# Deeper input prefetch and reordered Vector-engine work in the routing and shared-expert phase

A Trainium2 kernel in raw Bass, reviewed for correctness before it was run.

## The reference

~~~python
import numpy as np
import jax
import jax.numpy as jnp
def _softmax(x, axis=-1):
    return jax.nn.softmax(x, axis=axis)
def _gelu(x):
    return jax.nn.gelu(x, approximate=True)
def _silu(x):
    return jax.nn.silu(x)
def _sigmoid(x):
    return jax.nn.sigmoid(x)
def _layernorm(x, axis=-1, eps=1e-05):
    m = jnp.mean(x, axis=axis, keepdims=True)
    v = jnp.var(x, axis=axis, keepdims=True)
    return (x - m) / jnp.sqrt(v + eps)
def _scatter_add(tgt, idx, src, axis=0):
    return tgt.at[idx].add(src)
def _segment_sum(src, seg, n):
    return jax.ops.segment_sum(src, seg, n)
kernel_name = 'mk_macaron_d1_jaxref_r4_d79e43'
def setup_inputs(seed: int=0):
    np.random.seed(seed)
    _w = jnp.asarray
    def _L0_attn_setup():
        import jax, jax.numpy as jnp
        import numpy as np
        N_HEAD = 16
        PAGE_SIZE = 64
        ROPE_THETA = 10000.0
        def _rope_tables(T, D, dtype):
            inv = 1.0 / ROPE_THETA ** (np.arange(0, D, 2, dtype=np.float32) / D)
            ang = np.outer(np.arange(T, dtype=np.float32), inv)
            return (jnp.asarray(np.cos(ang), dtype), jnp.asarray(np.sin(ang), dtype))
        def _apply_rope(x, cos, sin):
            x1 = x[..., 0::2]
            x2 = x[..., 1::2]
            c = cos[None, :, None, :]
            s = sin[None, :, None, :]
            out = jnp.stack([x1 * c - x2 * s, x1 * s + x2 * c], axis=-1)
            return out.reshape(x.shape)
        key = jax.random.key(seed)
        ks = jax.random.split(key, 6)
        B, T, E = (2, 512, 256)
        L = E // 2
        sc = lambda fan: 1.0 / np.sqrt(fan)
        return {'x': jax.random.normal(ks[0], (B, T, E), jnp.float32), 'wq': jax.random.normal(ks[1], (E, E), jnp.float32) * sc(E), 'w_down': jax.random.normal(ks[2], (E, L), jnp.float32) * sc(E), 'wk_up': jax.random.normal(ks[3], (L, E), jnp.float32) * sc(L), 'wv_up': jax.random.normal(ks[4], (L, E), jnp.float32) * sc(L), 'wo': jax.random.normal(ks[5], (E, E), jnp.float32) * sc(E)}
    _L0_attn_in = _L0_attn_setup()
    def _L0_ffn_setup():
        import jax, jax.numpy as jnp
        import numpy as np
        E = 64
        K = 6
        CAP = 128
        ROUTE_SCALE = 1.0
        key = jax.random.key(seed)
        ks = jax.random.split(key, 9)
        B, S, D, I = (2, 256, 256, 176)
        SI = 2 * I
        s = 0.02
        return {'x': jax.random.normal(ks[0], (B, S, D), jnp.float32), 'gate_w': jax.random.normal(ks[1], (E, D), jnp.float32) * s, 'gate_b': jnp.zeros((E,), jnp.float32), 'w1': jax.random.normal(ks[2], (E, I, D), jnp.float32) * s, 'w2': jax.random.normal(ks[3], (E, D, I), jnp.float32) * s, 'w3': jax.random.normal(ks[4], (E, I, D), jnp.float32) * s, 'ws1': jax.random.normal(ks[5], (SI, D), jnp.float32) * s, 'ws2': jax.random.normal(ks[6], (D, SI), jnp.float32) * s, 'ws3': jax.random.normal(ks[7], (SI, D), jnp.float32) * s}
    _L0_ffn_in = _L0_ffn_setup()
    _d = {'L0_attn_x': _L0_attn_in['x'], 'L0_attn_wq': _L0_attn_in['wq'], 'L0_attn_w_down': _L0_attn_in['w_down'], 'L0_attn_wk_up': _L0_attn_in['wk_up'], 'L0_attn_wv_up': _L0_attn_in['wv_up'], 'L0_attn_wo': _L0_attn_in['wo'], 'L0_ffn_gate_w': _L0_ffn_in['gate_w'], 'L0_ffn_gate_b': _L0_ffn_in['gate_b'], 'L0_ffn_w1': _L0_ffn_in['w1'], 'L0_ffn_w2': _L0_ffn_in['w2'], 'L0_ffn_w3': _L0_ffn_in['w3'], 'L0_ffn_ws1': _L0_ffn_in['ws1'], 'L0_ffn_ws2': _L0_ffn_in['ws2'], 'L0_ffn_ws3': _L0_ffn_in['ws3']}
    _x0 = _d['L0_attn_x']
    _d['L0_attn_x'] = jax.random.normal(jax.random.fold_in(jax.random.key(seed), 1), (16, 512, 256), dtype=_x0.dtype)
    del _x0
    return _d
def reference(L0_attn_x, L0_attn_wq, L0_attn_w_down, L0_attn_wk_up, L0_attn_wv_up, L0_attn_wo, L0_ffn_gate_w, L0_ffn_gate_b, L0_ffn_w1, L0_ffn_w2, L0_ffn_w3, L0_ffn_ws1, L0_ffn_ws2, L0_ffn_ws3):
    def _L0_attn_ref(x, wq, w_down, wk_up, wv_up, wo):
        import jax, jax.numpy as jnp
        import numpy as np
        N_HEAD = 16
        PAGE_SIZE = 64
        ROPE_THETA = 10000.0
        def _rope_tables(T, D, dtype):
            inv = 1.0 / ROPE_THETA ** (np.arange(0, D, 2, dtype=np.float32) / D)
            ang = np.outer(np.arange(T, dtype=np.float32), inv)
            return (jnp.asarray(np.cos(ang), dtype), jnp.asarray(np.sin(ang), dtype))
        def _apply_rope(x, cos, sin):
            x1 = x[..., 0::2]
            x2 = x[..., 1::2]
            c = cos[None, :, None, :]
            s = sin[None, :, None, :]
            out = jnp.stack([x1 * c - x2 * s, x1 * s + x2 * c], axis=-1)
            return out.reshape(x.shape)
        B, T, E = x.shape
        H = N_HEAD
        D = E // H
        q = (x @ wq).reshape(B, T, H, D)
        lat = x @ w_down
        k = (lat @ wk_up).reshape(B, T, H, D)
        v = (lat @ wv_up).reshape(B, T, H, D)
        cos, sin = _rope_tables(T, D, x.dtype)
        q = _apply_rope(q, cos, sin)
        k = _apply_rope(k, cos, sin)
        scale = 1.0 / jnp.sqrt(jnp.asarray(D, x.dtype))
        scores = jnp.einsum('bqhd,bkhd->bhqk', q, k) * scale
        pages = jnp.arange(T) // PAGE_SIZE
        allowed = pages[None, :] <= pages[:, None]
        scores = jnp.where(allowed[None, None], scores, jnp.finfo(scores.dtype).min)
        attn = jax.nn.softmax(scores, axis=-1)
        out = jnp.einsum('bhqk,bkhd->bqhd', attn, v).reshape(B, T, E)
        return out @ wo
    def _L0_ffn_ref(x, gate_w, gate_b, w1, w2, w3, ws1, ws2, ws3):
        import jax, jax.numpy as jnp
        import numpy as np
        E = 64
        K = 6
        CAP = 128
        ROUTE_SCALE = 1.0
        shape = x.shape
        D = shape[-1]
        xf = x.reshape(-1, D)
        T = xf.shape[0]
        scores = jax.nn.softmax(xf @ gate_w.T, axis=-1)
        _, idx = jax.lax.top_k(scores + gate_b, K)
        weights = jnp.take_along_axis(scores, idx, axis=1) * ROUTE_SCALE
        flat_e = idx.reshape(-1)
        order = jnp.argsort(flat_e)
        se = flat_e[order]
        counts = jnp.bincount(flat_e, length=E)
        starts = jnp.cumsum(counts) - counts
        pos = jnp.arange(T * K) - starts[se]
        tok = order // K
        xb = jnp.zeros((E, CAP, D), xf.dtype).at[se, pos].set(xf[tok], mode='drop')
        h = jax.nn.silu(jnp.einsum('ecd,eid->eci', xb, w1)) * jnp.einsum('ecd,eid->eci', xb, w3)
        yb = jnp.einsum('eci,edi->ecd', h, w2)
        valid = (pos < CAP).astype(xf.dtype)
        contrib = yb[se, jnp.minimum(pos, CAP - 1)]
        wf = weights.reshape(-1)[order] * valid
        y = jnp.zeros_like(xf).at[tok].add(contrib * wf[:, None])
        z = jax.nn.silu(xf @ ws1.T) * (xf @ ws3.T) @ ws2.T
        return (y + z).reshape(shape)
    x = L0_attn_x
    x = x + 0.5 * _L0_ffn_ref(_layernorm(x, axis=-1), L0_ffn_gate_w, L0_ffn_gate_b, L0_ffn_w1, L0_ffn_w2, L0_ffn_w3, L0_ffn_ws1, L0_ffn_ws2, L0_ffn_ws3)
    x = x + _L0_attn_ref(_layernorm(x, axis=-1), L0_attn_wq, L0_attn_w_down, L0_attn_wk_up, L0_attn_wv_up, L0_attn_wo)
    x = x + 0.5 * _L0_ffn_ref(_layernorm(x, axis=-1), L0_ffn_gate_w, L0_ffn_gate_b, L0_ffn_w1, L0_ffn_w2, L0_ffn_w3, L0_ffn_ws1, L0_ffn_ws2, L0_ffn_ws3)
    return x
_drawn_inputs = setup_inputs
def setup_inputs(seed=0):
    import zlib
    import numpy as np
    out = dict(_drawn_inputs(seed))
    spreads = {'L0_ffn_gate_b': (0.0, 0.8)}
    factors = {'L0_ffn_gate_w': 8.0,
     'L0_ffn_w1': 8.0,
     'L0_ffn_w2': 8.0,
     'L0_ffn_w3': 8.0,
     'L0_ffn_ws1': 2.898,
     'L0_ffn_ws2': 2.871,
     'L0_ffn_ws3': 2.868}
    for name, (base, spread) in spreads.items():
        noise = np.random.default_rng([zlib.crc32(name.encode()), seed]).standard_normal(out[name].shape)
        drawn = base * np.exp(spread * noise) if base else spread * noise
        out[name] = jnp.asarray(drawn.astype(out[name].dtype))
    for name, factor in factors.items():
        out[name] = (out[name] * factor).astype(out[name].dtype)
    return out
~~~

## The kernel before

This version passed the check below.

Parts that the change does not touch are left out, as marked.

~~~python
import concourse.bass as bass
from concourse import mybir
from contextlib import ExitStack
F32 = mybir.dt.float32
BF16 = mybir.dt.bfloat16
I32 = mybir.dt.int32
U32 = mybir.dt.uint32
ALU = mybir.AluOpType
ACT = mybir.ActivationFunctionType
AX = mybir.AxisListType
P = 128
B, T, D = 16, 512, 256
TOK = B * T
NT = T // P
DC = D // P
E, K, CAP = 64, 6, 128
I = 176
IH = I // 2
SI = 2 * I
SJ = [128, 128, SI - 256]
ROW = D + E
DUMMY = TOK
H, HD = 16, 16
EPS = 1e-5
RING = 2
def token_stats(nc, dve, x, stats, mv):
# ... lines 27 to 29 left out
    for t in range(NT):
        last = nc.vector.bn_aggr(mv[:, t, :], stats[:, t, :])
    return last
def token_scales(nc, pool, mv, rstd, shift, w):
    nc.gpsimd.tensor_tensor(rstd[:], mv[:, :, 1], w.eps[:], ALU.add)
    nc.gpsimd.tensor_tensor(shift[:], mv[:, :, 0], w.minus_one[:], ALU.mult)
    pool.drain()
    nc.gpsimd.tensor_tensor(rstd[:], rstd[:], w.minus_half[:], ALU.pow)
    pool.drain()
    return nc.gpsimd.tensor_tensor(shift[:], shift[:], rstd[:], ALU.mult)
def token_normalise(nc, x, rstd, shift, xn):
    for t in range(NT):
        last = nc.scalar.activation(xn[:, t, 0:D], x[:, t, :], ACT.Identity, bias=shift[:, t:t + 1],
                                    scale=rstd[:, t:t + 1])
    return last
def wait_count(eng, semaphore, count):
    if not isinstance(count, int) or count > 0:
        eng.wait_ge(semaphore, count)
def route_and_share(nc, w, dram, src, acc, tag):
    N = B
    with ExitStack() as ctx:
        def sb(name, shape, dt=F32):
            return ctx.enter_context(nc.sbuf_tensor(f"{tag}_{name}", shape, dt))
        def ps(name, shape, dt=F32):
            return ctx.enter_context(nc.psum_tensor(f"{tag}_{name}", shape, dt))
        def sem(name):
            return ctx.enter_context(nc.semaphore(f"{tag}_{name}"))
        ws1T, ws3T = sb("ws1T", [P, DC, SI]), sb("ws3T", [P, DC, SI])
        ws2T = sb("ws2T", [P, 3, D])
        x = [sb(f"x{u}", [P, NT, D]) for u in range(2)]
        row = [sb(f"row{u}", [P, NT, ROW]) for u in range(2)]
        stats = sb("stats", [P, NT, 6])
        mv = sb("mv", [P, NT, 2])
        rstd = sb("rstd", [P, NT])
        shift = sb("shift", [P, NT])
        xnT = sb("xnT", [P, DC, T])
        gmax = sb("gmax", [P, NT])
        shifted = sb("shifted", [P, NT, E])
        expd = sb("expd", [P, NT, E])
        gsum = sb("gsum", [P, NT])
        grec = sb("grec", [P, NT])
        biased = sb("biased", [P, NT, E])
        top = sb("top", [P, NT, 8])
        topi = sb("topi", [P, NT, 8], U32)
# ... lines 74 to 91 left out
        zero = sb("zero", [P, P], BF16)
        p_turn = ps("p_turn", [P, T])
        p_gate = ps("p_gate", [P, 2, NT, E])
        p_table = ps("p_table", [P, T])
        p_up = [[ps(f"p_up{n}{g}", [P, T]) for g in range(2)] for n in range(RING)]
        p_z = ps("p_z", [P, 2, D])
        x_loaded = [sem(f"x_loaded{u}") for u in range(2)]
        acc_stored = [sem(f"acc_stored{u}") for u in range(2)]
        rows_stored = [sem(f"rows_stored{u}") for u in range(2)]
        shared_loaded = sem("shared_loaded")
        stats_ready = sem("stats_ready")
        scales_ready = sem("scales_ready")
        xn_ready = sem("xn_ready")
        turned = sem("turned")
        xnT_ready = sem("xnT_ready")
# ... lines 107 to 116 left out
        silu_ready = sem("silu_ready")
        hidden_ready = sem("hidden_ready")
        z_ready = sem("z_ready")
        acc_ready = sem("acc_ready")
        setup_done = sem("setup_done")
        def loop(eng, chunk):
            for u in range(2):
                chunk(u, 0, u, False)
            with eng.Fori(1, N // 2 - 1) as i:
                for u in range(2):
                    chunk(2 * i + u, i, u, False)
            chunk(N - 2, N // 2 - 1, 0, False)
            chunk(N - 1, N // 2 - 1, 1, True)
        with nc.Block() as block:
            @block.sync
            def _(sp):
                sp.dma_start(x[0][:], src[0]).then_inc(x_loaded[0], 16)
                sp.dma_start(ws1T[:], dram.ws1T).then_inc(shared_loaded, 16)
                sp.dma_start(ws3T[:], dram.ws3T).then_inc(shared_loaded, 16)
                for j in range(3):
                    sp.dma_start(ws2T[0:SJ[j], j, :], dram.ws2T[j * P:j * P + SJ[j], :]).then_inc(shared_loaded, 16)
                def chunk(c, i, u, last):
                    if not last:
                        if u == 0:
                            wait_count(sp, acc_stored[1], 16 * i)
                            sp.dma_start(x[1][:], src[c + 1]).then_inc(x_loaded[1], 16)
                        else:
                            sp.wait_ge(acc_stored[0], 16 * i + 16)
                            sp.dma_start(x[0][:], src[c + 1]).then_inc(x_loaded[0], 16)
                    sp.wait_ge(xn_ready, c + 1)
                    sp.wait_ge(probs_ready, c + 1)
                    sp.dma_start(dram.rows_chunks[c], row[u][:]).then_inc(rows_stored[u], 16)
                    sp.wait_ge(acc_ready, 2 * c + 2)
                    sp.dma_start(acc[c], x[u][:]).then_inc(acc_stored[u], 16)
                loop(sp, chunk)
                for u in range(2):
                    sp.wait_ge(acc_stored[u], 8 * N)
                    sp.wait_ge(rows_stored[u], 8 * N)
            @block.gpsimd
            def _(pool):
                def scales(c):
                    wait_count(pool, xn_ready, c)
                    pool.wait_ge(stats_ready, c + 1)
                    token_scales(nc, pool, mv, rstd, shift, w).then_inc(scales_ready, 1)
                scales(0)
                with pool.Fori(1, N) as c:
                    scales(c)
            @block.scalar
            def _(act):
                def evacuate(c):
                    for h in range(DC):
                        act.wait_ge(turned, DC * c + h + 1)
                        nc.scalar.copy(xnT[:, h, :], p_turn[:]).then_inc(xnT_ready, 1)
                def normalise(c, i, u):
                    wait_count(act, rows_stored[u], 16 * i)
                    act.wait_ge(scales_ready, c + 1)
                    token_normalise(nc, x[u], rstd, shift, row[u]).then_inc(xn_ready, 1)
                normalise(0, 0, 0)
                evacuate(0)
                def write_down(c):
                    act.wait_ge(picked_ready, c + 1)
                    wait_count(act, table_added, c)
                    nc.scalar.activation(who[:, :, :, 0, :].rearrange("p t k e -> p (t k) e"),
                                         pick[:].rearrange("p t k e -> p (t k) e"), ACT.Copy, scale=w.lane[:, 0:1])
                    for t in range(NT):
                        ins = nc.scalar.activation(who[:, t, :, 1, :], pick[:, t, :, :], ACT.Copy,
                                                   scale=tile_no[:, t:t + 1])
                    ins.then_inc(who_ready, 1)
                def chunk(c, i, u, last):
                    act.wait_ge(shifted_ready, c + 1)
                    nc.scalar.activation(expd[:], shifted[:], ACT.Exp).then_inc(exp_ready, 1)
                    for j in range(3):
                        n = (u + j) % RING
                        m = SJ[j]
                        act.wait_ge(hidden_ready, 3 * c + j + 1)
                        act.wait_ge(up_ready, 3 * c + j + 1)
                        nc.scalar.activation(silu[n][0:m, :], p_up[n][0][0:m, :], ACT.Silu).then_inc(silu_ready, 1)
                        if j == 0 and not last:
                            normalise(c + 1, i + u, 1 - u)
                    write_down(c)
                    if not last:
                        evacuate(c + 1)
                loop(act, chunk)
            @block.vector
            def _(dve):
                nc.vector.memset(earlier[:], 0.0)
                nc.vector.memset(zero[:], 0.0)
# ... lines 204 to 208 left out
                dve.sem_inc(setup_done, 1)
                def statistics(c, i, u):
                    dve.wait_ge(x_loaded[u], 16 * i + 16)
                    wait_count(dve, scales_ready, c)
                    token_stats(nc, dve, x[u], stats, mv).then_inc(stats_ready, 1)
                def multiply(c, u, j):
                    n = (u + j) % RING
                    m = SJ[j]
                    dve.wait_ge(silu_ready, 3 * c + j + 1)
                    nc.vector.tensor_tensor(hidden[j][0:m, :], silu[n][0:m, :], p_up[n][1][0:m, :],
                                            ALU.mult).then_inc(hidden_ready, 1)
                def slots(c, r):
                    if r == 0:
                        wait_count(dve, table_added, c)
                    for t in range(2 * r, 2 * r + 2):
                        for k in range(K):
                            ins = nc.vector.tensor_scalar(at_slot[:, t, k, :], slot_no[:], rank[:, t, k:k + 1],
                                                          None, ALU.is_equal)
                    ins.then_inc(slots_ready, 1)
                statistics(0, 0, 0)
                def chunk(c, i, u, last):
                    dve.wait_ge(logits_ready, c + 1)
                    nc.vector.tensor_reduce(gmax[:], p_gate[:, 0, :, :], AX.X, ALU.max)
                    dve.drain()
                    nc.vector.tensor_tensor(shifted[:], p_gate[:, 0, :, :],
                                            gmax[:].unsqueeze(2).to_broadcast([P, NT, E]),
                                            ALU.subtract).then_inc(shifted_ready, 1)
                    if not last:
                        statistics(c + 1, i + u, 1 - u)
                    multiply(c, u, 0)
                    dve.wait_ge(exp_ready, c + 1)
                    nc.vector.tensor_reduce(gsum[:], expd[:], AX.X, ALU.add)
                    dve.drain()
                    nc.vector.reciprocal(grec[:], gsum[:])
                    dve.drain()
                    nc.vector.tensor_tensor(row[u][:, :, D:ROW], expd[:],
                                            grec[:].unsqueeze(2).to_broadcast([P, NT, E]),
                                            ALU.mult).then_inc(probs_ready, 1)
                    dve.drain()
                    nc.vector.tensor_tensor(biased[:], row[u][:, :, D:ROW],
                                            w.gate_b[:].unsqueeze(1).to_broadcast([P, NT, E]), ALU.add)
                    dve.drain()
                    for t in range(NT):
                        nc.vector.max(top[:, t, :], biased[:, t, :])
                    dve.drain()
                    for t in range(NT):
                        nc.vector.max_index(topi[:, t, :], top[:, t, :], biased[:, t, :])
                    dve.drain()
                    nc.vector.tensor_copy(topf[:], topi[:, :, 0:K])
                    wait_count(dve, who_ready, c)
                    nc.vector.tensor_tensor(tile_no[:], tile_no[:], w.tiles_per_chunk[:], ALU.add)
                    dve.drain()
                    nc.vector.tensor_tensor(pick[:].rearrange("p t k e -> p (t k) e"),
                                            expert_no[:].unsqueeze(1).to_broadcast([P, NT * K, E]),
                                            topf[:].rearrange("p t k -> p (t k)").unsqueeze(2).to_broadcast([P, NT * K, E]),
                                            ALU.is_equal)
                    dve.drain()
                    nc.vector.tensor_tensor(pairs[:], pick[:, :, 0:3, :], pick[:, :, 3:6, :], ALU.add)
                    dve.drain()
                    nc.vector.tensor_tensor(picked[:], pairs[:, :, 0, :], pairs[:, :, 1, :], ALU.add)
                    dve.drain()
                    nc.vector.tensor_tensor(picked[:], picked[:], pairs[:, :, 2, :], ALU.add).then_inc(picked_ready, 1)
                    multiply(c, u, 1)
                    multiply(c, u, 2)
                    dve.wait_ge(ranks_ready, c + 1)
                    nc.vector.tensor_scalar(capped[:], p_gate[:, 1, :, :], float(2 * CAP - 1), None, ALU.min)
                    dve.drain()
                    nc.vector.tensor_tensor(prod[:], pick[:], capped[:].unsqueeze(2).to_broadcast([P, NT, K, E]), ALU.mult)
                    nc.vector.tensor_reduce(newer[:], picked[:].rearrange("p t e -> p e t"), AX.X, ALU.add)
                    dve.drain()
                    nc.vector.tensor_reduce(rank[:], prod[:], AX.X, ALU.add)
                    nc.vector.tensor_tensor(earlier[:], earlier[:], newer[:], ALU.add)
                    dve.drain()
                    for r in range(2):
                        slots(c, r)
                        dve.wait_ge(z_ready, 2 * c + r + 1)
                        nc.vector.scalar_tensor_tensor(x[u][:, 2 * r:2 * r + 2, :], p_z[:], 0.5,
                                                       x[u][:, 2 * r:2 * r + 2, :], ALU.mult,
                                                       ALU.add).then_inc(acc_ready, 1)
                loop(dve, chunk)
                dve.wait_ge(table_added, N)
                nc.vector.tensor_copy(table[:].rearrange("p a e -> p (a e)"), p_table[:, 0:2 * E])
                dve.drain()
                nc.vector.tensor_scalar(empty[:], table[:, 1, :], 0.0, w.dummy_row[:, 0:1], ALU.is_equal, ALU.mult)
                nc.vector.scalar_tensor_tensor(table[:, 0, :], table[:, 1, :], float(P), table[:, 0, :],
                                               ALU.mult, ALU.add)
                dve.drain()
                nc.vector.scalar_tensor_tensor(w.slot_token[:], table[:, 0, :], float(-P), empty[:],
                                               ALU.add, ALU.add)
            @block.tensor
            def _(pe):
                def turn(c, u, h):
                    pe.wait_ge(xn_ready, c + 1)
                    wait_count(pe, xnT_ready, DC * c + h)
                    for t in range(NT):
                        last = nc.tensor.transpose(p_turn[:, t * P:(t + 1) * P], row[u][:, t, h * P:(h + 1) * P],
                                                   w.ident[:])
                    last.then_inc(turned, 1)
                pe.wait_ge(setup_done, 1)
                pe.wait_ge(shared_loaded, 16 * 5)
                nc.tensor.matmul(p_table[:], zero[:], w.ones_row[:], start=True, stop=True)
                for h in range(DC):
                    turn(0, 0, h)
                def add_to_table(c):
                    pe.wait_ge(slots_ready, 2 * c + 2)
                    pe.wait_ge(who_ready, c + 1)
                    for t in range(NT):
                        for k in range(K):
                            ins = nc.tensor.matmul(p_table[:, 0:2 * E], at_slot[:, t, k, :],
                                                   who[:, t, k, :, :].rearrange("p a e -> p (a e)"),
                                                   start=False, stop=True, skip_group_check=True)
                    ins.then_inc(table_added, 1)
                def chunk(c, i, u, last):
                    pe.wait_ge(xnT_ready, DC * c + DC)
                    wait_count(pe, shifted_ready, c)
                    for t in range(NT):
                        for h in range(DC):
                            ins = nc.tensor.matmul(p_gate[:, 0, t, :], xnT[:, h, t * P:(t + 1) * P], w.gateT[:, h, :],
                                                   start=(h == 0), stop=(h == DC - 1))
                    ins.then_inc(logits_ready, 1)
                    for j in range(3):
# ... lines 330 to 332 left out
                        for g, ws in enumerate((ws1T, ws3T)):
                            for h in range(DC):
                                ins = nc.tensor.matmul(p_up[n][g][0:m, :], ws[:, h, j * P:j * P + m], xnT[:, h, :],
                                                       start=(h == 0), stop=(h == DC - 1))
                        ins.then_inc(up_ready, 1)
                        if j == 1 and not (isinstance(c, int) and c == 0):
                            add_to_table(c - 1)
                    if not last:
                        turn(c + 1, 1 - u, 0)
                    pe.wait_ge(picked_ready, c + 1)
                    for t in range(NT):
                        nc.tensor.matmul(p_gate[:, 1, t, :], w.before[:], picked[:, t, :], start=True, stop=False)
                        for s in range(t):
                            nc.tensor.matmul(p_gate[:, 1, t, :], w.ones[:], picked[:, s, :], start=False, stop=False)
                        ins = nc.tensor.matmul(p_gate[:, 1, t, :], w.ones[:], earlier[:], start=False, stop=True)
                    ins.then_inc(ranks_ready, 1)
                    for r in range(2):
                        pe.wait_ge(hidden_ready, 3 * c + 3 + RING)
                        wait_count(pe, acc_ready, 2 * c + r)
                        for s in range(2):
                            t = 2 * r + s
                            for j in range(3):
                                m = SJ[j]
                                ins = nc.tensor.matmul(p_z[:, s, :], hidden[j][0:m, t * P:(t + 1) * P],
                                                       ws2T[0:m, j, :], start=(j == 0), stop=(j == 2))
                        ins.then_inc(z_ready, 1)
                        if r == 0 and not last:
                            turn(c + 1, 1 - u, 1)
                loop(pe, chunk)
                add_to_table(N - 1)
def experts(nc, w, dram, acc, tag):
    WR = 4
    with ExitStack() as ctx:
        def sb(name, shape, dt=F32):
            return ctx.enter_context(nc.sbuf_tensor(f"{tag}_{name}", shape, dt))
        def ps(name, shape, dt=F32):
            return ctx.enter_context(nc.psum_tensor(f"{tag}_{name}", shape, dt))
        def sem(name):
            return ctx.enter_context(nc.semaphore(f"{tag}_{name}"))
        w13 = [sb(f"w13_{s}", [P, DC, SI]) for s in range(WR)]
        w2 = [sb(f"w2_{s}", [IH, 2, D]) for s in range(WR)]
        got = [sb(f"got{s}", [P, ROW]) for s in range(WR)]
        y = [sb(f"y{s}", [P, D]) for s in range(WR)]
        xT = [sb(f"xT{s}", [P, DC, CAP]) for s in range(2)]
        silu = [sb(f"silu{s}", [IH, 2, CAP]) for s in range(2)]
        hidden = [sb(f"hidden{s}", [IH, 2, CAP]) for s in range(2)]
        weight = sb("weight", [P, WR])
        p_turn = [ps(f"p_turn{s}", [P, DC, CAP]) for s in range(2)]
        p_up = [ps(f"p_up{s}", [P, 4, CAP]) for s in range(2)]
        p_y = [ps(f"p_y{s}", [P, D]) for s in range(2)]
# ... lines 383 to 392 left out
        y_scaled = sem("y_scaled")
        with nc.Block() as block:
            @block.sync
            def _(sp):
# ... lines 397 to 399 left out
                for s in range(WR):
                    load(s, 0, s)
                with sp.Fori(1, E // WR) as q:
                    for s in range(WR):
                        sp.wait_ge(y_ready, WR * q + s - WR + 1)
# ... lines 405 to 430 left out
            def _(act):
# ... lines 432 to 436 left out
                silus(0)
                with act.Fori(1, E // 2) as i:
                    silus(i)
            @block.vector
            def _(dve):
                def bring(e, q, s):
                    dve.wait_ge(turned, e + 1)
                    nc.vector.tensor_copy(xT[s % 2][:], p_turn[s % 2][:]).then_inc(xT_ready, 1)
                def multiply(e, q, s):
                    dve.wait_ge(silu_ready, e + 1)
                    nc.vector.tensor_tensor(hidden[s % 2][:], silu[s % 2][:], p_up[s % 2][0:IH, 2:4, :],
                                            ALU.mult).then_inc(hidden_ready, 1)
                def scale(e, q, s):
                    dve.wait_ge(y_ready, e + 1)
                    dve.wait_ge(y_free, e + 1)
                    nc.vector.tensor_scalar(y[s][:], p_y[s % 2][:], got[s][:, bass.ds(e + D, 1)], 0.5,
                                            ALU.mult, ALU.mult).then_inc(y_scaled, 1)
                pipeline(dve, bring, multiply, scale)
            @block.tensor
            def _(pe):
                def turn(e, q, s):
                    pe.wait_ge(gathered[s], 16 * q + 16)
                    for h in range(DC):
                        ins = nc.tensor.transpose(p_turn[s % 2][:, h, :], got[s][:, h * P:(h + 1) * P], w.ident[:])
                    ins.then_inc(turned, 1)
                def up(e, q, s):
                    pe.wait_ge(weights_loaded[s], 32 * q + 32)
                    pe.wait_ge(xT_ready, e + 1)
                    for g in range(4):
                        for h in range(DC):
                            ins = nc.tensor.matmul(p_up[s % 2][0:IH, g, :], w13[s][:, h, g * IH:(g + 1) * IH],
                                                   xT[s % 2][:, h, :], start=(h == 0), stop=(h == DC - 1))
                    ins.then_inc(up_ready, 1)
                def down(e, q, s):
                    pe.wait_ge(hidden_ready, e + 1)
                    for g in range(2):
                        ins = nc.tensor.matmul(p_y[s % 2][:], hidden[s % 2][:, g, :], w2[s][:, g, :],
                                               start=(g == 0), stop=(g == 1))
                    ins.then_inc(y_ready, 1)
                pipeline(pe, turn, up, down)
def pipeline(eng, first, second, third):
    first(0, 0, 0)
    first(1, 0, 1)
    second(0, 0, 0)
    with eng.Fori(0, E // 4 - 1) as q:
        for s in range(4):
            first(4 * q + s + 2, q + (s + 2) // 4, (s + 2) % 4)
            second(4 * q + s + 1, q + (s + 1) // 4, (s + 1) % 4)
            third(4 * q + s, q, s)
    last = E // 4 - 1
    for s in range(3):
        if s < 2:
            first(E - 2 + s, last, s + 2)
        second(E - 3 + s, last, s + 1)
        third(E - 4 + s, last, s)
    third(E - 1, last, 3)
HIGH, MIDDLE, LOW = range(3)
Q_SLOTS = [HIGH, HIGH, MIDDLE, HIGH, LOW, MIDDLE]
K_SLOTS = [HIGH, MIDDLE, HIGH, LOW, HIGH, MIDDLE]
SR = HD * len(Q_SLOTS)
MASK = 4
TOP = 3
QUADS = H // 4
HP = 32
PAGE = 64
SCALE = HD ** -0.5
SCORE_BANKS, MISC_BANKS, OUT_BANKS = 4, 2, 2
GROUPS = "ABC"
GROUP_BANKS = {"A": 4, "B": 4, "C": 2}
# ... lines 506 to 515 left out
PROJECT = [("XT", 0), ("XT", 1), ("LAT", 0), ("Q", 0), ("Q", 1), ("HIGH", 0), ("K", 0), ("HIGH", 1), ("SPLIT", 0),
           ("K", 1), ("SPLIT", 1), ("HIGH", 2), ("STATS",), ("HIGH", 3), ("SPLIT", 2), ("SPLIT", 3), ("NORM",)]
MAXIMA = quads_maxima([0, 1]) + [("MAX", 0)] + quads_maxima([2, 3]) + [("MAX", 1)]
def quads_probs(first, last):
    steps = []
    for g in range(first, last):
        steps += banks_of("S2", g, "A")
        if g > first:
            steps += [("PV", g - 1, "C")]
        steps += banks_of("S2", g, "B") + [("PV", g, "A")]
        if g > first:
            steps += [("OUT", g - 1)]
        steps += banks_of("S2", g, "C") + [("PV", g, "B")]
    return steps + [("PV", last - 1, "C")]
OUTPUTS = (quads_probs(0, QUADS) + [("STACK", 0), ("STACK", 1), ("OUT", QUADS - 1), ("V", 0), ("V", 1),
                                    ("AT", 0), ("AT", 1), ("WO", 0), ("WO", 1)])
PE_TIME = {"S1": 2, "S2": 2, "PV": 9, "OUT": 9, "AT": 9, "WO": 17, "XT": 9, "LAT": 17, "Q": 17, "K": 9, "V": 9}
def spread(main, side, first, last):
    out, side, done = [], list(side), 0
    total, count, given = sum(PE_TIME.get(s[0], 0) for s in main), len(side), 0
    for step in main:
        out.append(step)
        done += PE_TIME.get(step[0], 0)
        while side and given < count * (done / total - first) / (last - first):
            out.append(side.pop(0))
            given += 1
    return out + side
def without(steps, *kinds):
    return [s for s in steps if s[0] not in kinds]
AHEAD = [("STACK", 0), ("STACK", 1), ("V", 0), ("V", 1)]
FIRST_TURN = PROJECT + AHEAD
SECOND_TURN = spread(MAXIMA, PROJECT, 0.0, 0.6) + AHEAD
TURN = spread(spread(OUTPUTS, PROJECT, 0.0, 0.7), MAXIMA, 0.03, 0.97)
TURN_WITHOUT_NORM = without(TURN, "STATS", "NORM")
NEXT_TO_LAST_TURN = spread(without(OUTPUTS, "STACK", "NORM", "V"), MAXIMA, 0.03, 0.97)
LAST_TURN = without(OUTPUTS, "STACK", "NORM", "V")
MISC_STEPS = {"XT", "Q", "LAT", "K", "V", "OUT", "AT", "WO", "MAX"}
def count_misc(steps):
    return sum(s[0] in MISC_STEPS for s in steps)
def count_scores(steps):
    return sum(s[0] in ("S1", "S2") for s in steps)
class Places:
    def __init__(self, banks, earlier):
# ... lines 559 to 564 left out
def attention(nc, w, dram, src, dst, tag):
    with ExitStack() as ctx:
        def sb(name, shape, dt=F32):
            return ctx.enter_context(nc.sbuf_tensor(f"{tag}_{name}", shape, dt))
        def ps(name, shape, dt=F32):
            return ctx.enter_context(nc.psum_tensor(f"{tag}_{name}", shape, dt))
        def sem(name):
            return ctx.enter_context(nc.semaphore(f"{tag}_{name}"))
# ... lines 573 to 581 left out
        stats, mv = sb("stats", [P, NT, 6]), sb("mv", [P, NT, 2])
        rstd, shift = sb("rstd", [P, NT]), sb("shift", [P, NT])
        xnT = sb("xnT", [P, DC, T])
        latT = sb("latT", [P, T])
# ... lines 586 to 607 left out
        mask_ready, mask_placed = sem("mask_ready"), sem("mask_placed")
        x_loaded = sem("x_loaded")
        residual_loaded = sem("residual_loaded")
        stats_ready, scales_ready, xn_ready = sem("stats_ready"), sem("scales_ready"), sem("xn_ready")
        rope_ready, high_ready, rest_ready = sem("rope_ready"), sem("high_ready"), sem("rest_ready")
        middle_ready, low_ready = sem("middle_ready"), sem("low_ready")
# ... lines 614 to 624 left out
        def places(b):
            if isinstance(b, int) and b < 0:
                earlier = [(FIRST_TURN, b + 2)]
            elif isinstance(b, int) and b == B - 1:
                earlier = [(FIRST_TURN, 1), (SECOND_TURN, 1), (TURN, B - 2), (NEXT_TO_LAST_TURN, 1)]
            else:
                earlier = [(FIRST_TURN, 1), (SECOND_TURN, 1), (TURN, b)]
            return (Places(MISC_BANKS, [(count_misc(steps), number) for steps, number in earlier]),
                    Places(SCORE_BANKS, [(count_scores(steps), number) for steps, number in earlier]))
        def turns(eng, turn):
            turn(-2, 0, FIRST_TURN, *places(-2))
            turn(-1, 1, SECOND_TURN, *places(-1))
            with eng.Fori(0, B // 2 - 2) as i:
                for u in range(2):
                    turn(2 * i + u, u, TURN, *places(2 * i + u))
            turn(B - 4, 0, TURN, *places(B - 4))
            turn(B - 3, 1, TURN_WITHOUT_NORM, *places(B - 3))
            turn(B - 2, 0, NEXT_TO_LAST_TURN, *places(B - 2))
            turn(B - 1, 1, LAST_TURN, *places(B - 1))
        with nc.Block() as block:
            @block.sync
            def _(sp):
                sp.dma_start(x[:], src[0]).then_inc(x_loaded, 16)
                for to, fro in ((wq[:], dram.wq), (w_down[:], dram.w_down), (wk[:], dram.wk), (wv[:], dram.wv),
                                (wo[:], dram.wo), (cos[:], dram.cos), (sin[:], dram.sin),
# ... lines 650 to 653 left out
                for u in range(2):
                    for row, to in enumerate((qs, ks)):
                        sp.dma_start(to[u][SR:SR + MASK, :, :],
                                     mask16[SR:SR + MASK, row, :].unsqueeze(1).to_broadcast([MASK, H, T])
                                     ).then_inc(mask_placed, 16)
                sp.dma_start(residual[:], src[0]).then_inc(residual_loaded, 16)
                def store_parts(r, j, u):
                    if r == 0:
# ... lines 662 to 665 left out
                def stack(kind, j, u):
                    sp.wait_ge(parts_stored[kind], 32 * j + 32)
                    to, slots = ((qs, Q_SLOTS), (ks, K_SLOTS))[kind]
                    for s, part in enumerate(slots):
                        sp.dma_start(to[u][s * HD:(s + 1) * HD, :, :],
                                     dram.parts[u, kind, part, :, :].rearrange("(h d) t -> d h t", d=HD)
                                     ).then_inc(stack_loaded, 16)
                def turn(b, u, steps, misc, scores):
                    n, j = b + 1, b + 2
                    last_scores = None
                    for step in steps:
# ... lines 677 to 682 left out
                        if step == ("XT", 1) and ("STATS",) in steps:
                            sp.wait_ge(misc_free[m], used + 1)
                            sp.dma_start(x[:], src[j + 1]).then_inc(x_loaded, 16)
                        if step[0] == "SPLIT":
                            store_parts(step[1], j, u)
# ... lines 688 to 699 left out
                        elif step == ("WO", 1):
                            sp.wait_ge(misc_free[m], used + 1)
                            sp.dma_start(dst[b], residual[:]).then_inc(result_stored, 16)
                            if steps is not LAST_TURN:
                                sp.wait_ge(result_stored, 16 * b + 16)
                                sp.dma_start(residual[:], src[b + 1]).then_inc(residual_loaded, 16)
                turns(sp, turn)
                sp.wait_ge(result_stored, 16 * B)
            @block.gpsimd
            def _(pool):
                def scales(n):
                    wait_count(pool, xn_ready, n)
                    pool.wait_ge(stats_ready, n + 1)
                    token_scales(nc, pool, mv, rstd, shift, w).then_inc(scales_ready, 1)
                def turn(b, u, steps, misc, scores):
                    n, j = b + 1, b + 2
                    for step in steps:
# ... lines 717 to 743 left out
            def _(act):
                def normalise(n):
                    act.wait_ge(scales_ready, n + 1)
                    token_normalise(nc, x, rstd, shift, x).then_inc(xn_ready, 1)
                def turn(b, u, steps, misc, scores):
                    n, j = b + 1, b + 2
                    def bank():
# ... lines 751 to 816 left out
            def _(dve):
                swap_pairs = [i ^ 1 for i in range(32)]
                def statistics(n):
                    dve.wait_ge(x_loaded, 16 * n + 16)
                    wait_count(dve, scales_ready, n)
                    token_stats(nc, dve, x, stats, mv).then_inc(stats_ready, 1)
                def turn(b, u, steps, misc, scores):
                    n, j = b + 1, b + 2
                    for step in steps:
# ... lines 826 to 902 left out
            def _(pe):
                pe.wait_ge(setup_loaded, 16 * 8)
                def turn(b, u, steps, misc, scores):
                    n, j = b + 1, b + 2
                    def take_misc():
# ... lines 908 to 918 left out
                    for step in steps:
# ... lines 920 to 996 left out
                        elif kind == "XT":
                            m = take_misc()
                            pe.wait_ge(xn_ready, j + 1)
                            for t in range(NT):
                                ins = nc.tensor.transpose(p_misc[m][:, t * P:(t + 1) * P],
# ... lines 1002 to 1029 left out
def load_resident(nc, ctx, dram):
    def sb(name, shape, dt=F32):
        return ctx.enter_context(nc.sbuf_tensor(name, shape, dt))
# ... lines 1033 to 1052 left out
    loaded = ctx.enter_context(nc.semaphore("resident_loaded"))
    wrote = ctx.enter_context(nc.semaphore("dummy_rows_written"))
    zeroed = ctx.enter_context(nc.semaphore("zeroed"))
    blank = sb("blank", [P, ROW])
    with nc.Block() as block:
        @block.sync
        def _(sp):
            n = 0
            for dst, src in ((w.gateT, dram.gateT), (w.gate_b, dram.gate_b), (w.ident, dram.ident), (w.small, dram.small),
                             (iota_slot_f, dram.iota_slot), (w.iota_expert, dram.iota_expert), (before_f, dram.before)):
                sp.dma_start(dst[:], src).then_inc(loaded, 16)
                n += 16
            sp.wait_ge(zeroed, 1)
# ... lines 1066 to 1095 left out
def kernel(**inputs):
# ... lines 1097 to 1101 left out
    def put(name, a):
        a = np.ascontiguousarray(a)
        arrays[name] = a
        return nc.dram_tensor(name, a.shape, mybir.dt.from_np(a.dtype), kind="ExternalInput").ap()
# ... lines 1106 to 1129 left out
    def scratch(name, shape, dt=F32):
        return nc.dram_tensor(name, shape, dt, kind="Internal").ap()
# ... lines 1132 to 1143 left out
    dram.cos = put("cos_in", np.tile(np.repeat(np.cos(angle).T, 2, axis=0), (P // HD, 1)).astype(np.float32))
    signed = np.stack([-np.sin(angle).T, np.sin(angle).T], axis=1).reshape(HD, T)
    dram.sin = put("sin_in", np.tile(signed, (P // HD, 1)).astype(np.float32))
# ... lines 1147 to 1153 left out
    out = nc.dram_tensor("out", (TOK + P, D), F32, kind="ExternalOutput").ap()
# ... lines 1155 to 1161 left out
~~~

## The change

The change widens the token-tile ring of `route_and_share` from two buffers to four, so a chunk's input is loaded two chunks ahead. LayerNorm statistics also run two chunks ahead, in the gap after the first half of the residual accumulate. On the Vector engine the softmax and top-k chain now comes before the first gated multiply, and the slot comparisons follow the accumulates. The loop is unrolled by four to match the ring, while `row` stays double-buffered by parity.

~~~diff
--- before.py
+++ after.py
@@ -46,8 +46,9 @@
     if not isinstance(count, int) or count > 0:
         eng.wait_ge(semaphore, count)
 def route_and_share(nc, w, dram, src, acc, tag):
     N = B
+    XR = 4
     with ExitStack() as ctx:
         def sb(name, shape, dt=F32):
             return ctx.enter_context(nc.sbuf_tensor(f"{tag}_{name}", shape, dt))
         def ps(name, shape, dt=F32):
@@ -55,9 +56,9 @@
         def sem(name):
             return ctx.enter_context(nc.semaphore(f"{tag}_{name}"))
         ws1T, ws3T = sb("ws1T", [P, DC, SI]), sb("ws3T", [P, DC, SI])
         ws2T = sb("ws2T", [P, 3, D])
-        x = [sb(f"x{u}", [P, NT, D]) for u in range(2)]
+        x = [sb(f"x{u}", [P, NT, D]) for u in range(XR)]
         row = [sb(f"row{u}", [P, NT, ROW]) for u in range(2)]
         stats = sb("stats", [P, NT, 6])
         mv = sb("mv", [P, NT, 2])
         rstd = sb("rstd", [P, NT])
@@ -94,10 +95,10 @@
         p_gate = ps("p_gate", [P, 2, NT, E])
         p_table = ps("p_table", [P, T])
         p_up = [[ps(f"p_up{n}{g}", [P, T]) for g in range(2)] for n in range(RING)]
         p_z = ps("p_z", [P, 2, D])
-        x_loaded = [sem(f"x_loaded{u}") for u in range(2)]
-        acc_stored = [sem(f"acc_stored{u}") for u in range(2)]
+        x_loaded = [sem(f"x_loaded{u}") for u in range(XR)]
+        acc_stored = [sem(f"acc_stored{u}") for u in range(XR)]
         rows_stored = [sem(f"rows_stored{u}") for u in range(2)]
         shared_loaded = sem("shared_loaded")
         stats_ready = sem("stats_ready")
         scales_ready = sem("scales_ready")
@@ -119,40 +120,41 @@
         z_ready = sem("z_ready")
         acc_ready = sem("acc_ready")
         setup_done = sem("setup_done")
         def loop(eng, chunk):
-            for u in range(2):
-                chunk(u, 0, u, False)
-            with eng.Fori(1, N // 2 - 1) as i:
-                for u in range(2):
-                    chunk(2 * i + u, i, u, False)
-            chunk(N - 2, N // 2 - 1, 0, False)
-            chunk(N - 1, N // 2 - 1, 1, True)
+            for u in range(XR):
+                chunk(u, 0, u, XR)
+            with eng.Fori(1, N // XR - 1) as i:
+                for u in range(XR):
+                    chunk(XR * i + u, i, u, XR)
+            for u in range(XR):
+                chunk(N - XR + u, N // XR - 1, u, XR - 1 - u)
+        def later(i, u, steps):
+            return i + (u + steps) // XR, (u + steps) % XR
         with nc.Block() as block:
             @block.sync
             def _(sp):
-                sp.dma_start(x[0][:], src[0]).then_inc(x_loaded[0], 16)
+                for u in range(2):
+                    sp.dma_start(x[u][:], src[u]).then_inc(x_loaded[u], 16)
                 sp.dma_start(ws1T[:], dram.ws1T).then_inc(shared_loaded, 16)
                 sp.dma_start(ws3T[:], dram.ws3T).then_inc(shared_loaded, 16)
                 for j in range(3):
                     sp.dma_start(ws2T[0:SJ[j], j, :], dram.ws2T[j * P:j * P + SJ[j], :]).then_inc(shared_loaded, 16)
-                def chunk(c, i, u, last):
-                    if not last:
-                        if u == 0:
-                            wait_count(sp, acc_stored[1], 16 * i)
-                            sp.dma_start(x[1][:], src[c + 1]).then_inc(x_loaded[1], 16)
-                        else:
-                            sp.wait_ge(acc_stored[0], 16 * i + 16)
-                            sp.dma_start(x[0][:], src[c + 1]).then_inc(x_loaded[0], 16)
+                def chunk(c, i, u, left):
+                    if left >= 2:
+                        to_i, to_u = later(i, u, 2)
+                        wait_count(sp, acc_stored[to_u], 16 * to_i)
+                        sp.dma_start(x[to_u][:], src[c + 2]).then_inc(x_loaded[to_u], 16)
                     sp.wait_ge(xn_ready, c + 1)
                     sp.wait_ge(probs_ready, c + 1)
-                    sp.dma_start(dram.rows_chunks[c], row[u][:]).then_inc(rows_stored[u], 16)
+                    sp.dma_start(dram.rows_chunks[c], row[u % 2][:]).then_inc(rows_stored[u % 2], 16)
                     sp.wait_ge(acc_ready, 2 * c + 2)
                     sp.dma_start(acc[c], x[u][:]).then_inc(acc_stored[u], 16)
                 loop(sp, chunk)
+                for u in range(XR):
+                    sp.wait_ge(acc_stored[u], 16 * N // XR)
                 for u in range(2):
-                    sp.wait_ge(acc_stored[u], 8 * N)
-                    sp.wait_ge(rows_stored[u], 8 * N)
+                    sp.wait_ge(rows_stored[u], 16 * N // 2)
             @block.gpsimd
             def _(pool):
                 def scales(c):
                     wait_count(pool, xn_ready, c)
@@ -167,11 +169,11 @@
                     for h in range(DC):
                         act.wait_ge(turned, DC * c + h + 1)
                         nc.scalar.copy(xnT[:, h, :], p_turn[:]).then_inc(xnT_ready, 1)
                 def normalise(c, i, u):
-                    wait_count(act, rows_stored[u], 16 * i)
+                    wait_count(act, rows_stored[u % 2], 16 * (XR // 2 * i + u // 2))
                     act.wait_ge(scales_ready, c + 1)
-                    token_normalise(nc, x[u], rstd, shift, row[u]).then_inc(xn_ready, 1)
+                    token_normalise(nc, x[u], rstd, shift, row[u % 2]).then_inc(xn_ready, 1)
                 normalise(0, 0, 0)
                 evacuate(0)
                 def write_down(c):
                     act.wait_ge(picked_ready, c + 1)
@@ -181,21 +183,21 @@
                     for t in range(NT):
                         ins = nc.scalar.activation(who[:, t, :, 1, :], pick[:, t, :, :], ACT.Copy,
                                                    scale=tile_no[:, t:t + 1])
                     ins.then_inc(who_ready, 1)
-                def chunk(c, i, u, last):
+                def chunk(c, i, u, left):
                     act.wait_ge(shifted_ready, c + 1)
                     nc.scalar.activation(expd[:], shifted[:], ACT.Exp).then_inc(exp_ready, 1)
                     for j in range(3):
                         n = (u + j) % RING
                         m = SJ[j]
                         act.wait_ge(hidden_ready, 3 * c + j + 1)
                         act.wait_ge(up_ready, 3 * c + j + 1)
                         nc.scalar.activation(silu[n][0:m, :], p_up[n][0][0:m, :], ACT.Silu).then_inc(silu_ready, 1)
-                        if j == 0 and not last:
-                            normalise(c + 1, i + u, 1 - u)
+                        if j == 0 and left:
+                            normalise(c + 1, *later(i, u, 1))
                     write_down(c)
-                    if not last:
+                    if left:
                         evacuate(c + 1)
                 loop(act, chunk)
             @block.vector
             def _(dve):
@@ -225,28 +227,26 @@
                             ins = nc.vector.tensor_scalar(at_slot[:, t, k, :], slot_no[:], rank[:, t, k:k + 1],
                                                           None, ALU.is_equal)
                     ins.then_inc(slots_ready, 1)
                 statistics(0, 0, 0)
-                def chunk(c, i, u, last):
+                statistics(1, 0, 1)
+                def chunk(c, i, u, left):
                     dve.wait_ge(logits_ready, c + 1)
                     nc.vector.tensor_reduce(gmax[:], p_gate[:, 0, :, :], AX.X, ALU.max)
                     dve.drain()
                     nc.vector.tensor_tensor(shifted[:], p_gate[:, 0, :, :],
                                             gmax[:].unsqueeze(2).to_broadcast([P, NT, E]),
                                             ALU.subtract).then_inc(shifted_ready, 1)
-                    if not last:
-                        statistics(c + 1, i + u, 1 - u)
-                    multiply(c, u, 0)
                     dve.wait_ge(exp_ready, c + 1)
                     nc.vector.tensor_reduce(gsum[:], expd[:], AX.X, ALU.add)
                     dve.drain()
                     nc.vector.reciprocal(grec[:], gsum[:])
                     dve.drain()
-                    nc.vector.tensor_tensor(row[u][:, :, D:ROW], expd[:],
+                    nc.vector.tensor_tensor(row[u % 2][:, :, D:ROW], expd[:],
                                             grec[:].unsqueeze(2).to_broadcast([P, NT, E]),
                                             ALU.mult).then_inc(probs_ready, 1)
                     dve.drain()
-                    nc.vector.tensor_tensor(biased[:], row[u][:, :, D:ROW],
+                    nc.vector.tensor_tensor(biased[:], row[u % 2][:, :, D:ROW],
                                             w.gate_b[:].unsqueeze(1).to_broadcast([P, NT, E]), ALU.add)
                     dve.drain()
                     for t in range(NT):
                         nc.vector.max(top[:, t, :], biased[:, t, :])
@@ -257,8 +257,9 @@
                     nc.vector.tensor_copy(topf[:], topi[:, :, 0:K])
                     wait_count(dve, who_ready, c)
                     nc.vector.tensor_tensor(tile_no[:], tile_no[:], w.tiles_per_chunk[:], ALU.add)
                     dve.drain()
+                    multiply(c, u, 0)
                     nc.vector.tensor_tensor(pick[:].rearrange("p t k e -> p (t k) e"),
                                             expert_no[:].unsqueeze(1).to_broadcast([P, NT * K, E]),
                                             topf[:].rearrange("p t k -> p (t k)").unsqueeze(2).to_broadcast([P, NT * K, E]),
                                             ALU.is_equal)
@@ -279,13 +280,15 @@
                     nc.vector.tensor_reduce(rank[:], prod[:], AX.X, ALU.add)
                     nc.vector.tensor_tensor(earlier[:], earlier[:], newer[:], ALU.add)
                     dve.drain()
                     for r in range(2):
-                        slots(c, r)
                         dve.wait_ge(z_ready, 2 * c + r + 1)
                         nc.vector.scalar_tensor_tensor(x[u][:, 2 * r:2 * r + 2, :], p_z[:], 0.5,
                                                        x[u][:, 2 * r:2 * r + 2, :], ALU.mult,
                                                        ALU.add).then_inc(acc_ready, 1)
+                        if r == 0 and left >= 2:
+                            statistics(c + 2, *later(i, u, 2))
+                        slots(c, r)
                 loop(dve, chunk)
                 dve.wait_ge(table_added, N)
                 nc.vector.tensor_copy(table[:].rearrange("p a e -> p (a e)"), p_table[:, 0:2 * E])
                 dve.drain()
@@ -296,13 +299,13 @@
                 nc.vector.scalar_tensor_tensor(w.slot_token[:], table[:, 0, :], float(-P), empty[:],
                                                ALU.add, ALU.add)
             @block.tensor
             def _(pe):
-                def turn(c, u, h):
+                def turn(c, p, h):
                     pe.wait_ge(xn_ready, c + 1)
                     wait_count(pe, xnT_ready, DC * c + h)
                     for t in range(NT):
-                        last = nc.tensor.transpose(p_turn[:, t * P:(t + 1) * P], row[u][:, t, h * P:(h + 1) * P],
+                        last = nc.tensor.transpose(p_turn[:, t * P:(t + 1) * P], row[p][:, t, h * P:(h + 1) * P],
                                                    w.ident[:])
                     last.then_inc(turned, 1)
                 pe.wait_ge(setup_done, 1)
                 pe.wait_ge(shared_loaded, 16 * 5)
@@ -317,9 +320,9 @@
                             ins = nc.tensor.matmul(p_table[:, 0:2 * E], at_slot[:, t, k, :],
                                                    who[:, t, k, :, :].rearrange("p a e -> p (a e)"),
                                                    start=False, stop=True, skip_group_check=True)
                     ins.then_inc(table_added, 1)
-                def chunk(c, i, u, last):
+                def chunk(c, i, u, left):
                     pe.wait_ge(xnT_ready, DC * c + DC)
                     wait_count(pe, shifted_ready, c)
                     for t in range(NT):
                         for h in range(DC):
@@ -336,10 +339,10 @@
                                                        start=(h == 0), stop=(h == DC - 1))
                         ins.then_inc(up_ready, 1)
                         if j == 1 and not (isinstance(c, int) and c == 0):
                             add_to_table(c - 1)
-                    if not last:
-                        turn(c + 1, 1 - u, 0)
+                    if left:
+                        turn(c + 1, (u + 1) % 2, 0)
                     pe.wait_ge(picked_ready, c + 1)
                     for t in range(NT):
                         nc.tensor.matmul(p_gate[:, 1, t, :], w.before[:], picked[:, t, :], start=True, stop=False)
                         for s in range(t):
@@ -355,10 +358,10 @@
                                 m = SJ[j]
                                 ins = nc.tensor.matmul(p_z[:, s, :], hidden[j][0:m, t * P:(t + 1) * P],
                                                        ws2T[0:m, j, :], start=(j == 0), stop=(j == 2))
                         ins.then_inc(z_ready, 1)
-                        if r == 0 and not last:
-                            turn(c + 1, 1 - u, 1)
+                        if r == 0 and left:
+                            turn(c + 1, (u + 1) % 2, 1)
                 loop(pe, chunk)
                 add_to_table(N - 1)
 def experts(nc, w, dram, acc, tag):
     WR = 4
~~~

## The check

The check is the build for the chip, then a run in the instruction-level simulator with its race detector on. The run must end, and the outputs must be finite and agree with the reference within bounds. The ways it can end:

A. it passes
B. a data race: two accesses to the same memory (SBUF, PSUM or DRAM) that nothing orders, a PSUM bank conflict among them
C. a semaphore race: a wait that different increments can meet, or an increment or clear that is not ordered with a wait and can change what the wait sees
D. deadlock or hang: instructions wait on each other for ever, whether the build finds the cycle, the simulator stops, or the run times out
E. NaN or inf turns up in an output or on the way
F. wrong values: finite, but they differ from the reference by more than the check allows
G. a read of memory that was never written or still holds another tile's data, or an access out of bounds
H. the build refuses the kernel: no space, an operand or instruction that the hardware rules do not allow, or a check of the builder such as low-precision accumulation
I. the chip stops the program with an error

## The review, before the run

N is 16 and XR is 4. The loop covers chunks 0–3, then `Fori(1, 3)` covers 4–11, then 12–15 with `left` = 3, 2, 1, 0. Loads and statistics run under `left >= 2`, so the last ones are for chunk 15, and `src[c + 2]` stays in range.

**x ring.** The load for c+2 reuses the buffer of chunk c-2.
- `wait_count(sp, acc_stored[to_u], 16 * to_i)` asks for exactly `to_i` earlier stores. Chunk 2 gives (1, 0), so 16 on `acc_stored[0]`, which is chunk 0's store.
- That store follows `acc_ready`. The statistics read precedes `acc_ready` in Vector order, and SP waited on `xn_ready` for the normalise read.
- Each buffer has its own load semaphore, and `x_loaded[u] >= 16 * i + 16` matches its use count.
- Final waits are 64 per x buffer (four stores) and 128 per row buffer (eight stores). Both are exact.

**row ring.** `16 * (XR // 2 * i + u // 2)` equals 16·(c//2). For chunk 4, `later(0, 3, 1)` is (1, 0), giving 32, which is the stores of chunks 0 and 2.
- The probability columns have no wait of their own. They are ordered because `normalise(c)` waits for the store on ACT before exp(c), and the Vector engine waits on `exp_ready`.
- PE's reads of `row` finish before `evacuate` on ACT, ahead of the next normalise into that buffer.

**stats, mv, rstd, shift.** These are still single buffers although statistics run further ahead, so they deserve the most suspicion.
- `statistics(1, 0, 1)` directly follows `statistics(0, 0, 0)` but waits `scales_ready >= 1`. That is reached only after the last `bn_aggr` of chunk 0 and Pool's read of `mv`.
- `statistics(c + 2)` waits `scales_ready >= c + 2`, so `scales(c+1)` has read `mv`. That needs only `normalise(c)` and `statistics(c+1)`, both earlier.
- `scales(c+2)` waits `xn_ready >= c + 2`, so rstd and shift are not overwritten before `normalise(c+1)` ends.

**Delayed `multiply(c, u, 0)`.** This is the most likely place for a cycle.
- `hidden_ready` must start at RING for the existing waits to work, so silu j=2 needs `multiply(c, 0)`.
- That multiply now follows exp(c), top-k and `who_ready >= c`. They need exp, silu j=0 and `write_down(c-1)`, all earlier on ACT.
- `add_to_table(c-1)` after up j=1 needs `slots(c-1)` and `who_ready >= c`, both from the previous chunk.
- `write_down(c)` comes after silu j=2, but nothing before `multiply(c, 0)` waits for it. No cycle remains.
- XR is even, so `(u + j) % RING` still equals the parity of 3c+j.

**Statistics between the accumulates.** The load of c+2 is issued at the start of SP chunk c. It needs SP past chunk c-1, whose `acc_ready >= 2c` is already met, so the Vector wait cannot block the accumulate that SP needs.

**Slots after accumulate.** `rank` is drained before the r loop. `slots(c, 0)` waits `table_added >= c`, which PE raises earlier in chunk c. `add_to_table(c)` waits `2 * c + 2` slots.

**PSUM.** The eight one-bank tensors are unchanged. As the Trainium skill's PSUM page warns, two engines on one bank and quadrant collide, and both halves of `p_gate` share a bank. PE's next logits follow z r=1, which waits `acc_ready >= 2c + 1`, after the Vector read of `p_gate[:, 1]`. `p_z` uses the same wait. A `p_up` pair is reused after `hidden_ready`; that PE wait is in omitted lines and was already needed.

**hidden.** `multiply(c+1, 0)` follows the wait on `z_ready` 2c+2, so PE has finished reading `hidden[0]`.

**Same-engine drains.** `topf` and `tile_no` are drained before the inserted multiply, and `pick` keeps the drain after it. The accumulate and the statistics touch different x buffers.

**Space.** Two more x buffers add 8 KiB per partition to a phase of under 100 KiB, and there are four more semaphores. Arithmetic and accumulation order are unchanged.

The place that deserves the least trust is the single `mv`/`rstd` pair under two-ahead statistics. Its waits close with the numbers above.

A 91%, B 3%, C 1%, D 2%, E 0.5%, F 1%, G 0.5%, H 1%, I 0%

Forecast: A

## The result

The version passed the check.

## Why

The version passed, as did the one before it. The change holds because each buffer that moved further ahead has a wait counted for its new distance.

**The x ring.** SP loads chunk c+2 behind `wait_count(sp, acc_stored[to_u], 16 * to_i)`. For chunk 2, `later(0, 2, 2)` gives (1, 0). The wait is therefore 16 on `acc_stored[0]`, the store of chunk 0 from that same buffer. Asking for one store less would not wait for that store. At the end each x buffer has had four stores, so `16 * N // XR` is 64. The old bound `8 * N` is 128, which a four-buffer ring never reaches. Keeping it for `acc_stored` would hang SP.

**Statistics between the two accumulates.** In Vector code order, `statistics(c + 2, ...)` stands before the r = 1 accumulate. It waits for `x_loaded` of chunk c+2. SP issues that load at the head of its chunk c, having needed nothing from the Vector engine later than `acc_ready` at 2c, which chunk c-1 already supplied. Had the load been placed after `sp.wait_ge(acc_ready, 2 * c + 2)`, SP would wait for the r = 1 accumulate while the Vector engine, stopped in front of it, waited for SP's load.

**Single `stats`, `mv`, `rstd`, `shift`.** The distance grew to two chunks but these tensors were not doubled. `wait_count(dve, scales_ready, c)`, called with c+2, keeps `mv` until Pool has finished `scales(c+1)`. Pool's `wait_count(pool, xn_ready, c)` keeps `rstd` and `shift` until the previous normalise ends. Both waits count by chunk number, so they remain exact. Pool's `scales(c+1)` needs `normalise(c)` and `statistics(c+1)`, which for c of at least 1 belong to chunk c-1 on their engines and for c = 0 stand ahead of the loop. No cycle forms.

**The row ring.** It keeps two buffers while the loop is unrolled by four. `16 * (XR // 2 * i + u // 2)` is 16·(c // 2). With the old `16 * i`, chunk 3 would have i = 0 and no wait, and ACT could overwrite `row[1]` while chunk 1's store was reading it. The probability columns are covered indirectly: ACT runs `normalise(c)`, with its store wait, before the Exp that raises `exp_ready` for chunk c.

**The delayed multiply.** `multiply(c, u, 0)` now follows the top-k chain and `wait_count(dve, who_ready, c)`. That count comes from `write_down(c-1)`, which ACT finishes before it starts chunk c. `write_down(c-1)` needs `table_added` at c-1, which PE raises inside its chunk c-1. The silu for j = 0 follows the Exp of chunk c on ACT; besides `up_ready` it waits for multiplies of chunk c-1, if `hidden_ready` starts at `RING`. In the code shown, nothing that `multiply(c, u, 0)` waits for lies behind it. `hidden[0]` is free because the Vector engine already waited for `z_ready` at 2c in the previous chunk.

**Slots after the accumulate.** `rank` is followed by `dve.drain()` before the r loop, and `slots` still raises two increments per chunk. `add_to_table` therefore still meets `2 * c + 2`.

**What the evidence does not settle.** The starting value of `hidden_ready`, PE's wait before reusing `p_up`, and the inside of `token_stats` are in lines left out. Whether the reordering saves time is not shown. The slips described above were not run.

## On a chip

The pass says nothing about speed on a chip, and no chip run is shown. The Trainium skill's Vector engine page says that the automatic pipeline flush between Vector instructions does not make a same-engine read after write safe, so the new order leans on the explicit `dve.drain()` calls in the code, and any inside `token_stats` are left out above.

## The review in hindsight

The forecast was right. The step that decided it was working the two-ahead statistics with numbers. `scales_ready >= c + 2` was traced to `scales(c+1)`, and the load of c+2 was shown to need SP past chunk c-1, whose `acc_ready >= 2c` is already met. That closed the overwrite of `mv` and the possible cycle between SP and the Vector engine. The row formula was also reduced to 16·(c//2), which is a place where an unroll from two to four can go wrong.

One step was weaker than it reads. "a phase of under 100 KiB" is given without a sum, rests partly on allocations in lines left out, and does not count the tensors from `load_resident` that stay in place. The added 8 KiB is correct, and the build accepted the kernel, so the conclusion stands. For `p_up` the review rightly said that the PE wait was not visible.

## What to carry to other kernels

When one ring is widened and the loop is unrolled to match, recount every wait on the rings that stayed at their old size, because the trip index now advances once per four chunks instead of once per two. Recompute the closing waits from the number of uses per buffer. When a wait is moved earlier in an engine's order, check that its producer does not depend, directly or through other engines, on anything that the waiting engine issues after that wait.
